# A change to a kernel

A Trainium2 kernel in Tile for eight cores. Each change is traced through the code before it is run; then its result is given, and at the end why.

## The inputs

From the reference program:

~~~python
kernel_name = 'mk_vit_tower_d1_tok_img1024_r4_9b05f6'
~~~

The reference program's inputs, by name, type and shape, before any split over the cores:

~~~text
x: bfloat16 [32, 3, 96, 96]
L0_tok_W: bfloat16 [256, 768]
L0_tok_b: bfloat16 [256]
L0_tok_cls_token: bfloat16 [1, 1, 256]
L0_tok_pos_embedding: bfloat16 [1, 37, 256]
L0_attn_Wq: bfloat16 [256, 256]
L0_attn_bq: bfloat16 [256]
L0_attn_Wk: bfloat16 [256, 256]
L0_attn_bk: bfloat16 [256]
L0_attn_Wv: bfloat16 [256, 256]
L0_attn_bv: bfloat16 [256]
L0_attn_Wo: bfloat16 [256, 256]
L0_attn_bo: bfloat16 [256]
L0_attn_gamma: bfloat16 [256]
L0_attn_beta: bfloat16 [256]
L0_ffn_switch_w: bfloat16 [256, 8]
L0_ffn_switch_b: bfloat16 [8]
L0_ffn_w1: bfloat16 [8, 256, 1024]
L0_ffn_b1: bfloat16 [8, 1024]
L0_ffn_w2: bfloat16 [8, 1024, 256]
L0_ffn_b2: bfloat16 [8, 256]
~~~

## The kernel

This version passes the check below.

~~~python
import contextlib
import numpy as np
from concourse import mybir
import concourse.bass as bass
from concourse.libnrt import PhysicalAddress, get_dma_mask_from_physical, logical_to_physical_core_id
BF = mybir.dt.bfloat16
F16 = mybir.dt.float16
F32 = mybir.dt.float32
AL = mybir.AluOpType
AF = mybir.ActivationFunctionType
AX = mybir.AxisListType
NEG = -1e30
CAP = 64
LIM = 64
def input_shard_spec():
    return {"x": (("core_a", "core_b", "hbm"), None, None, None)}
def _consts():
    import ml_dtypes
    cols = {}
    parts = []
    off = 0
    def add(name, a):
        nonlocal off
        full = np.zeros((128, a.shape[1]), np.float32)
        full[: a.shape[0]] = a
        cols[name] = (off, 128, a.shape[1])
        parts.append(full)
        off += a.shape[1]
    p = np.arange(128)
    sel = np.zeros((128, 128))
    for c in range(128):
        t = c % 64
        if t < 37:
            sel[t, c] = 1
            sel[37, c] = 1 if t > 0 else 0
            sel[38, c] = 1 if t == 0 else 0
        else:
            sel[39, c] = 1
    add("sel", sel)
    t = np.arange(37)
    mask = np.zeros((40, 37))
    mask[:37] = np.where(t[None, :] > t[:, None], NEG, 0.0)
    mask[39] = 1.0
    add("mask", mask)
    pads = [q for q in range(128) if q % 64 >= 37]
    negI = np.where((p[:, None] % 64) == t[None, :], -1.0, 0.0)
    blk = ((p[:, None] // 64) == (p[None, :] // 64)) * ((p[:, None] % 64) < 37) * 1.0
    for q, k in zip(pads, range(1, 37)):
        negI[q] = np.where(k > t, NEG, 0.0)
        blk[q] = (p % 64) == k
    add("negI", negI)
    add("blk", blk)
    add("hmask", ((p[:, None] // 16) == np.arange(8)[None, :]) * 1.0)
    add("iota8", np.where((p[:, None] % 64) < 37, np.arange(8)[None, :], -1.0))
    add("tri", (p[:, None] < p[None, :]) * 1.0)
    add("off8", np.tile(np.arange(8)[None, :] * 256.0, (128, 1)))
    add("offr", np.stack([np.arange(8) * 256.0, np.ones(8)]))
    return np.concatenate(parts, 1).astype(ml_dtypes.bfloat16), cols
def kernel(tc, ins, outs):
    nc = tc.nc
    out = outs[0]
    x = ins["x"]
    carr, cidx = _consts()
    cdram = nc.inline_tensor(carr, name="kconsts")
    NS = 8 * CAP
    with contextlib.ExitStack() as st:
        sb = st.enter_context(tc.sbuf_pool(name="sb", bufs=1))
        ps = st.enter_context(tc.psum_pool(name="ps", bufs=7))
        fps = st.enter_context(tc.psum_pool(name="fps", bufs=1))
        def pst(shape, dt=F32):
            n = int(np.prod(shape[1:]))
            t = ps.tile([128, 2048 // (4 if dt == F32 else 2)], dt, name="bank", tag="bank")
            v = t[:, 0:n]
            if len(shape) == 3:
                v = v.rearrange("p (a b) -> p a b", b=shape[2])
            elif len(shape) == 4:
                v = v.rearrange("p (a b c) -> p a b c", b=shape[2], c=shape[3])
            return v
        xa = sb.tile([72, 1536], BF, name="xa")
        nc.sync.dma_start(out=xa[:], in_=x.rearrange("b c (hp ph) w -> (b c hp) (ph w)", ph=16))
        wsb = sb.tile([128, 2, 768], BF, name="wsb")
        nc.scalar.dma_start(out=wsb[:], in_=ins["L0_tok_W"].rearrange("(a p) k -> p a k", p=128))
        nc.scalar.preload_act_table_set("natural_log_exp_and_others")
        cst = sb.tile([128, carr.shape[1]], BF, name="cst")
        nc.sync.dma_start(out=cst[:], in_=cdram[:, :])
        def C(name):
            o, r, w = cidx[name]
            return cst[0:r, o: o + w]
        identt = sb.tile([128, 128], BF, name="identt")
        nc.gpsimd.memset(identt[:], 1.0)
        nc.gpsimd.affine_select(out=identt[:], in_=identt[:], compare_op=AL.is_equal, fill=0.0,
                                base=0, pattern=[[-1, 128]], channel_multiplier=1)
        ident = identt[:]
        zt = sb.tile([128, 512], BF, name="zt")
        nc.vector.memset(zt[:].bitcast(mybir.dt.uint32), 0)
        pos = sb.tile([128, 256], BF, name="pos")
        nc.vector.memset(pos[:].bitcast(mybir.dt.uint32), 0)
        rows = sb.tile([128, 5, 256], BF, name="rows")
        nc.vector.memset(rows[:].rearrange("p a b -> p (a b)").bitcast(mybir.dt.uint32), 0)
        swb = sb.tile([128, 8], BF, name="swb")
        nc.vector.memset(swb[:], 0.0)
        nc.gpsimd.dma_start(out=pos[0:37, :], in_=ins["L0_tok_pos_embedding"][0])
        nc.gpsimd.dma_start(out=pos[37:38, :], in_=ins["L0_tok_b"][:].unsqueeze(0))
        nc.gpsimd.dma_start(out=pos[38:39, :], in_=ins["L0_tok_cls_token"][0])
        wk = sb.tile([128, 2, 256], BF, name="wk")
        wq = sb.tile([128, 2, 256], BF, name="wq")
        wv = sb.tile([128, 2, 256], BF, name="wv")
        wo = sb.tile([128, 2, 256], BF, name="wo")
        for t, n in ((wk, "Wk"), (wq, "Wq"), (wv, "Wv"), (wo, "Wo")):
            nc.sync.dma_start(out=t[:], in_=ins["L0_attn_" + n].rearrange("(a p) k -> p a k", p=128))
        bnat = sb.tile([68, 128], BF, name="bnat")
        nc.gpsimd.dma_start(out=bnat[0:2, :], in_=ins["L0_attn_bq"].rearrange("(a p) -> a p", p=128))
        nc.gpsimd.dma_start(out=bnat[2:4, :], in_=ins["L0_attn_bk"].rearrange("(a p) -> a p", p=128))
        swt = sb.tile([128, 2, 8], BF, name="swt")
        nc.scalar.dma_start(out=swt[:], in_=ins["L0_ffn_switch_w"].rearrange("(a p) k -> p a k", p=128))
        for i, (n, eng) in enumerate((("bv", nc.gpsimd), ("gamma", nc.sync), ("beta", nc.sync), ("bo", nc.sync))):
            eng.dma_start(out=rows[0:1, i, :], in_=ins["L0_attn_" + n][:].unsqueeze(0))
        nc.sync.dma_start(out=bnat[4:68, :], in_=ins["L0_ffn_b1"].rearrange("e (a p) -> (e a) p", p=128))
        b2 = sb.tile([128, 4, 256], BF, name="b2")
        last_small = nc.gpsimd.dma_start(out=swb[0:1, :], in_=ins["L0_ffn_switch_b"][:].unsqueeze(0))
        w1a = sb.tile([128, 8, 2, 1024], BF, name="w1a")
        w2a = sb.tile([128, 8, 8, 256], BF, name="w2a")
        w1 = []
        w2 = []
        nw = 0
        for e in range(8):
            a = w1a[:, e]
            b = w2a[:, e]
            for t, s in ((a, ins["L0_ffn_w1"][e].rearrange("(a p) f -> p a f", p=128)),
                         (b, ins["L0_ffn_w2"][e].rearrange("(a p) d -> p a d", p=128))):
                d = nc.sync.dma_start(out=t, in_=s)
                nw += 1
                if nw == 9:
                    for j in range(2):
                        nc.sync.dma_start(out=b2[64 * j: 64 * j + 64], in_=ins["L0_ffn_b2"].rearrange("(k j) d -> j k d", j=2)[j].partition_broadcast(64))
                if nw == 1:
                    tc.add_manual_dep(d.ins, last_small.ins.name, mybir.DependencyInfo(
                        mybir.DependencyClass.Sync, mybir.DependencyReason.DATA), reason="bulk weights after the small loads")
            w1.append(a)
            w2.append(b)
        epst = sb.tile([128, 1], F32, name="epst")
        nc.vector.memset(epst[:], 1e-5)
        ones = sb.tile([128, 128], BF, name="ones")
        nc.vector.memset(ones[:], 1.0)
        bosh = sb.tile([128, 8], BF, name="bosh")
        bosr = sb.tile([128, 8], BF, name="bosr")
        nc.gpsimd.memset(bosr[:], 0.0)
        xT = sb.tile([128, 6, 4, 64], BF, name="xT")
        nc.vector.memset(xT[:].rearrange("p a b c -> p (a b c)").bitcast(mybir.dt.uint32), 0)
        va = sb.tile([128, 2, 16, 17], BF, name="va")
        nc.gpsimd.memset(va[:], 1.0)
        pT = [[sb.tile([128, 296 + 32], BF, name=f"pT{g}{c}") for c in range(2)] for g in range(2)]
        for g in range(2):
            for c in range(2):
                nc.gpsimd.memset(pT[g][c][:, 296:], 1.0)
        qT = sb.tile([128, 2, 4, 64], BF, name="qT")
        nc.gpsimd.memset(qT[:], 0.0)
        iot = sb.tile([128, NS], F16, name="iot")
        ioti = sb.tile([128, NS], mybir.dt.int32, name="ioti")
        nc.gpsimd.iota(ioti[:], pattern=[[256, 8], [1, CAP]], base=1, channel_multiplier=0)
        nc.gpsimd.tensor_copy(iot[:], ioti[:])
        every = sb.tile([128, 7, 512], BF, name="every")
        hmx = sb.tile([128, 8, 74], BF, name="hmx")
        nc.gpsimd.tensor_copy(hmx[:], C("hmask").unsqueeze(2).to_broadcast((128, 8, 74)))
        nIx = sb.tile([128, 37, 8], BF, name="nIx")
        nc.gpsimd.tensor_copy(nIx[:], C("negI").unsqueeze(2).to_broadcast((128, 37, 8)))
        fbank = fps.tile([128, 512], F32, name="fbank")
        def fill(n, w=512):
            for _ in range(n):
                nc.tensor.matmul(fbank[:, 0:w], zt[:, 0:128], zt[:, 0:w], start=True, stop=True)
        DVE = mybir.EngineType.DVE
        st.enter_context(tc.manual_schedule(engines={
            mybir.EngineType.PE, mybir.EngineType.DVE, mybir.EngineType.Activation}))
        fill(6)
        xav = xa[:].rearrange("p (h ph wp pw) -> p h ph wp pw", h=2, ph=8, wp=6)
        xap = sb.tile([72, 2, 6, 8, 16], BF, name="xap")
        for h in range(2):
            nc.vector.tensor_copy(xap[:, h], xav[:, h].rearrange("p ph wp pw -> p wp ph pw"))
        xps = []
        for h in range(2):
            p = pst([128, 3, 4, 36])
            pv = p.rearrange("p c b (hp wp) -> p b c hp wp", wp=6)
            for wp in range(6):
                nc.tensor.matmul(pv[:, :, :, :, wp], xap[:, h, wp].rearrange("p a b -> p (a b)"), ident[0:72, 0:72], start=True, stop=True)
            xps.append(p)
        xTv = xT[:].rearrange("p (c h) b t -> p h c b t", h=2)
        nc.scalar.copy(xTv[:, 0, :, :, 1:37], xps[0])
        nc.vector.tensor_copy(xTv[:, 1, :, :, 1:37], xps[1])
        wT = sb.tile([128, 2, 6, 128], BF, name="wT")
        wTv = wT[:].rearrange("p e k c -> p k e c")
        for kh in range(2):
            p = pst([128, 3, 2, 128], BF)
            for k in range(3):
                for ec in range(2):
                    nc.tensor.transpose(p[:, k, ec, :], wsb[:, ec, (3 * kh + k) * 128: (3 * kh + k) * 128 + 128], ident)
            if kh == 0:
                nc.scalar.copy(wTv[:, 0:3], p)
            else:
                nc.vector.tensor_copy(wTv[:, 3:6], p)
        LN = {}
        def rstd(mv, name):
            ln = sb.tile([128, 1], F32, name=name + "ln")
            nc.scalar.activation(ln[:], mv[:, 1:2], AF.Ln, bias=epst[:, 0:1])
            LN[name] = ln
            rs = sb.tile([128, 1], F32, name=name + "rs")
            nc.scalar.activation(rs[:], ln[:], AF.Exp, scale=-0.5)
            return rs
        def stats(src, name):
            s6 = sb.tile([128, 6], F32, name=name + "s6")
            nc.vector.bn_stats(s6[:], src)
            mv = sb.tile([128, 2], F32, name=name + "mv")
            nc.vector.bn_aggr(mv[:], s6[:])
            return mv, rstd(mv, name)
        hb = sb.tile([128, 2, 256], F32, name="hb")
        hs = [sb.tile([128, 256], F32, name=f"hs{g}") for g in range(2)]
        xnT = sb.tile([128, 2, 256], BF, name="xnT")
        h2 = sb.tile([128, 2, 256], BF, name="h2")
        h2T = sb.tile([128, 2, 256], BF, name="h2T")
        xn2 = sb.tile([128, 2, 256], BF, name="xn2")
        onehot = sb.tile([128, 2, 8], BF, name="onehot")
        prob = sb.tile([128, 2], F32, name="prob")
        kb = sb.tile([128, 2, 8, 4, 64], BF, name="kb")
        nc.gpsimd.memset(kb[:].rearrange("p c h i t -> p (c h i) t")[:, :, 37:64], 0.0)
        kT = sb.tile([128, 2, 148], BF, name="kT")
        gb = sb.tile([128, 512], F32, name="gb")
        swbb = sb.tile([128, 8], F32, name="swbb")
        bcol = sb.tile([128, 68], F32, name="bcol")
        bq4 = sb.tile([128, 2], F32, name="bq4")
        wo2 = sb.tile([128, 2, 2, 256], BF, name="wo2")
        swc = sb.tile([128, 2, 2, 8], BF, name="swc")
        G = [dict(), dict()]
        def embed(g):
            G[g]["h"] = pst([128, 256])
            for k in range(6):
                nc.tensor.matmul(G[g]["h"], xT[:, k, 2 * g: 2 * g + 2, :].rearrange("p a b -> p (a b)"),
                                 wT[:, :, k, :], start=(k == 0), stop=False)
            nc.tensor.matmul(G[g]["h"], C("sel"), pos[:], start=False, stop=True)
        def apply1(g):
            mv, rs = G[g]["st"]
            xn = sb.tile([128, 256], BF, name=f"xn{g}")
            nc.vector.tensor_scalar(xn[:], G[g]["h"], mv[:, 0:1], rs[:, 0:1], AL.subtract, AL.mult)
            G[g]["xn"] = xn
        def xt(src, dst, eng=None):
            q = pst([128, 2, 128], BF)
            for c in range(2):
                nc.tensor.transpose(q[:, c, :], src[:, c * 128: c * 128 + 128], ident)
            if eng is None:
                nc.scalar.copy(dst, q)
            else:
                eng.tensor_copy(dst, q)
        def cmp(k, g):
            return xnT[:, k, g * 128: g * 128 + 128].rearrange("p (i t) -> p i t", t=64)[:, :, 0:37]
        def proj(g):
            for n, w in (("K", wk), ("Q", wq)):
                p = pst([128, 2, 74])
                for c in range(2):
                    for k in range(2):
                        nc.tensor.matmul(p[:, c, :], w[:, k, c * 128: c * 128 + 128], cmp(k, g), start=(k == 0), stop=(k == 1))
                G[g][n] = p
        def kev(g):
            for c in range(2):
                nc.scalar.activation(kT[:, c, g * 74: g * 74 + 74], G[g]["K"][:, c, :], AF.Identity, bias=bcol[:, 2 + c: 3 + c])
        def qev(g, c):
            nc.vector.tensor_scalar(qT[:, c, 2 * g: 2 * g + 2, 0:37], G[g]["Q"][:, c, :].rearrange("p (i t) -> p i t", t=37),
                                    0.25, bq4[:, c: c + 1], AL.mult, AL.add)
        def kbld(g, c):
            kk = kT[:, c, g * 74: g * 74 + 74].rearrange("p (i t) -> p i t", t=37)
            hm = hmx[:].rearrange("p h (i t) -> p h i t", t=37)
            n = 6 - 2 * g
            nc.vector.tensor_tensor(kb[:, c, 0:n, 2 * g: 2 * g + 2, 0:37], kk.unsqueeze(1).to_broadcast((128, n, 2, 37)), hm[:, 0:n], AL.mult)
            return nc.gpsimd.tensor_tensor(kb[:, c, n:8, 2 * g: 2 * g + 2, 0:37], kk.unsqueeze(1).to_broadcast((128, 8 - n, 2, 37)), hm[:, n:8], AL.mult)
        def vproj(g):
            p = pst([128, 256])
            for k in range(2):
                nc.tensor.matmul(p, xnT[:, k, g * 128: g * 128 + 128], wv[:, k, :], start=(k == 0), stop=False)
            nc.tensor.matmul(p, ones[:], rows[:, 0, :], start=False, stop=True)
            nc.scalar.copy(va[:, g, :, 0:16], p.rearrange("p (h d) -> p h d", d=16))
        def scores(g, c):
            S = pst([128, 8, 37])
            nc.tensor.matmul(S, C("sel"), C("mask").unsqueeze(1).to_broadcast((128, 8, 37)), start=True, stop=False)
            for j in range(2):
                nc.tensor.matmul(S[64 * j: 64 * j + 64], qT[:, c, 2 * g + j, :], kb[:, c, :, 2 * g + j, 0:37], start=False, stop=True)
            G[g]["S", c] = S
        def scoresT(g, c):
            T = pst([128, 8, 37])
            for h in range(8):
                for j in range(2):
                    nc.tensor.matmul(T[64 * j: 64 * j + 64, h, :], kb[:, c, h, 2 * g + j, :], qT[:, c, 2 * g + j, 0:37], start=(h == 0), stop=False)
            G[g]["T", c] = T
        def smax(g, c):
            m = sb.tile([128, 8], BF, name=f"m{g}{c}")
            nc.vector.tensor_reduce(m[:], G[g]["S", c], AX.X, AL.max)
            D = sb.tile([128, 37, 8], BF, name=f"D{g}{c}")
            nc.vector.tensor_tensor(D[:], m[:].unsqueeze(1).to_broadcast((128, 37, 8)), nIx[:], AL.mult)
            G[g]["D", c] = D
        def sexp(g, c):
            T = G[g]["T", c]
            nc.tensor.matmul(T, C("blk"), G[g]["D", c][:].rearrange("p t h -> p h t"), start=False, stop=True)
            nc.scalar.activation(pT[g][c][:, 0:296], T.rearrange("p a b -> p (a b)"), AF.Exp)
        def pv(g, c):
            if c == 0:
                G[g]["O"] = pst([128, 16, 17])
            O = G[g]["O"]
            for h in range(8):
                hh = c * 8 + h
                for j in range(2):
                    nc.tensor.matmul(O[64 * j: 64 * j + 64, hh, :], pT[g][c][64 * j: 64 * j + 37, h * 37: h * 37 + 64],
                                     va[64 * j: 64 * j + 37, g, hh, :], start=True, stop=True)
        def onorm(g):
            O = G[g]["O"]
            ri = sb.tile([128, 16], F32, name=f"ri{g}")
            nc.vector.reciprocal(ri[:], O[:, :, 16])
            on = sb.tile([128, 16, 16], BF, name=f"on{g}")
            nc.vector.tensor_tensor(on[:], O[:, :, 0:16], ri[:].unsqueeze(2).to_broadcast((128, 16, 16)), AL.mult)
            G[g]["on"] = on
        def oprojT(g):
            q = pst([128, 2, 128], BF)
            for c in range(2):
                nc.tensor.transpose(q[:, c, :], G[g]["on"][:].rearrange("p a b -> p (a b)")[:, c * 128: c * 128 + 128], ident)
            return q
        def oprojC(g, q):
            oT = sb.tile([128, 2, 128], BF, name=f"oT{g}")
            nc.scalar.copy(oT[:], q)
            G[g]["oT"] = oT
        def oproj(g, eng=None):
            oT = sb.tile([128, 2, 128], BF, name=f"oT{g}")
            xt(G[g]["on"][:].rearrange("p a b -> p (a b)"), oT[:], eng)
            G[g]["oT"] = oT
        def wproj(g, i):
            y = pst([128, 256])
            nc.tensor.matmul(y, ones[:], rows[:, 3 + i, :], start=True, stop=False)
            for c in range(2):
                nc.tensor.matmul(y, G[g]["oT"][:, c, :], wo2[:, c, i, :], start=False, stop=(c == 1))
            G[g]["y", i] = y
        def uproj(g):
            u = pst([128, 8])
            nc.tensor.matmul(u, ones[:], bosr[:], start=True, stop=False)
            for c in range(2):
                for i in range(2):
                    nc.tensor.matmul(u, G[g]["oT"][:, c, :], wshl[:, i, c, :], start=False, stop=(c + i == 2))
            G[g]["u"] = u
        yrs = sb.tile([128, 2], F32, name="yrs")
        yln = sb.tile([128, 2], F32, name="yln")
        ysq = sb.tile([128, 2], F32, name="ysq")
        mvt = sb.tile([128, 2, 2], F32, name="mvt")
        mvb = sb.tile([128, 2, 2], F32, name="mvb")
        vbe = sb.tile([128, 2], F32, name="vbe")
        nmb = sb.tile([128, 2], F32, name="nmb")
        hbc = sb.tile([128, 2, 256], F32, name="hbc")
        cov = sb.tile([128, 2], F32, name="cov")
        qq = sb.tile([128, 2], F32, name="qq")
        ln3 = sb.tile([128, 2], F32, name="ln3")
        rs3 = sb.tile([128, 2], F32, name="rs3")
        mean2 = sb.tile([128, 2], F32, name="mean2")
        nb3 = sb.tile([128, 2], F32, name="nb3")
        ub = sb.tile([128, 2, 8], F32, name="ub")
        uv = sb.tile([128, 2, 8], F32, name="uv")
        def one(t, g):
            return t[:, g: g + 1]
        def hbstat(g):
            s6 = sb.tile([128, 6], F32, name=f"hbs6{g}")
            nc.vector.bn_stats(s6[:], hb[:, g, :])
            G[g]["hs6"] = s6
        def hbder():
            for g in range(2):
                nc.vector.bn_aggr(mvb[:, g, :], G[g]["hs6"][:])
            nc.vector.tensor_scalar(nmb[:], mvb[:, :, 0], -2.0 / 256, None, AL.mult)
            nc.vector.tensor_scalar(vbe[:], mvb[:, :, 1], 1e-5, None, AL.add)
        def hbcen(g):
            nc.scalar.activation(hbc[:, g, :], hb[:, g, :], AF.Identity, bias=nmb[:, g: g + 1], scale=2.0 / 256)
        def ysum(g):
            yj = sb.tile([128, 256], F32, name=f"yj{g}")
            nc.scalar.activation(yj[:], G[g]["y", 0], AF.Square, accum_out=one(ysq, g))
        def ylog(g):
            nc.scalar.activation(one(yln, g), one(ysq, g), AF.Ln, bias=epst[:, 0:1], scale=1.0 / 256)
        def yexp(g):
            nc.scalar.activation(one(yrs, g), one(yln, g), AF.Exp, scale=-0.5)
        def tstat(g):
            s6 = sb.tile([128, 6], F32, name=f"ts6{g}")
            nc.vector.bn_stats(s6[:], G[g]["y", 1])
            G[g]["s6"] = s6
        def tcov(g):
            tj = sb.tile([128, 256], F32, name=f"tj{g}")
            nc.vector.scalar_tensor_tensor(tj[:], G[g]["y", 1], 1.0, hbc[:, g, :], AL.mult, AL.mult, accum_out=one(cov, g))
        def taggr(g):
            nc.vector.bn_aggr(mvt[:, g, :], G[g]["s6"][:])
        def varq(g):
            nc.vector.tensor_scalar(one(qq, g), mvt[:, g, 1:2], one(yrs, g), one(cov, g), AL.mult, AL.add)
        def log3(g):
            nc.scalar.activation(one(ln3, g), one(qq, g), AF.Ln, bias=one(vbe, g), scale=one(yrs, g))
        def exp3(g):
            nc.scalar.activation(one(rs3, g), one(ln3, g), AF.Exp, scale=-0.5)
        def meanh(g):
            nc.gpsimd.tensor_scalar(one(mean2, g), mvt[:, g, 0:1], one(yrs, g), mvb[:, g, 0:1], AL.mult, AL.add)
        def uvec(g):
            nc.vector.scalar_tensor_tensor(uv[:, g, :], G[g]["u"], one(yrs, g), ub[:, g, :], AL.mult, AL.add)
        def resid(g):
            nc.vector.scalar_tensor_tensor(h2[:, g, :], G[g]["y", 1], one(yrs, g), hb[:, g, :], AL.mult, AL.add)
        def nbias(g):
            nc.gpsimd.tensor_scalar(one(nb3, g), one(mean2, g), -1.0, one(rs3, g), AL.mult, AL.mult)
        def apply3(g):
            nc.scalar.activation(xn2[:, g, :], h2[:, g, :], AF.Identity, bias=one(nb3, g), scale=one(rs3, g))
        def routeL(g):
            L = sb.tile([128, 8], F32, name=f"L{g}")
            nc.vector.scalar_tensor_tensor(L[:], uv[:, g, :], one(rs3, g), swbb[:], AL.mult, AL.add)
            G[g]["L"] = L
        def routeM(g):
            m8 = sb.tile([128, 8], F32, name=f"m8{g}")
            nc.vector.max(m8[:], G[g]["L"][:])
            G[g]["m8"] = m8
        def routeI(g):
            mi = sb.tile([128, 8], mybir.dt.uint32, name=f"mi{g}")
            nc.vector.max_index(mi[:], G[g]["m8"][:], G[g]["L"][:])
            G[g]["mi"] = mi
        def routeO(g):
            nc.vector.tensor_tensor(onehot[:, g, :], C("iota8"), G[g]["mi"][:, 0:1].to_broadcast((128, 8)), AL.is_equal)
        def rprob(g):
            nm = sb.tile([128, 1], F32, name=f"nm{g}")
            nc.gpsimd.tensor_scalar(nm[:], G[g]["m8"][:, 0:1], -1.0, None, AL.mult)
            ex = sb.tile([128, 8], F32, name=f"ex{g}")
            G[g]["ex"] = ex
            se = sb.tile([128, 1], F32, name=f"se{g}")
            nc.scalar.activation(ex[:], G[g]["L"][:], AF.Exp, bias=nm[:, 0:1], accum_out=se[:, 0:1])
            G[g]["se"] = se
        def rprob2(g):
            nc.vector.reciprocal(prob[:, g: g + 1], G[g]["se"][:])
            nc.gpsimd.tensor_scalar(h2p[:, g, :], h2[:, g, :], G[g]["se"][:, 0:1], None, AL.mult)
        slot = sb.tile([128, 2], F32, name="slot")
        tmp = sb.tile([128, 2, 8], F32, name="tmp")
        Sel = sb.tile([128, 2, NS], BF, name="Sel")
        xsT = sb.tile([128, 2, NS], BF, name="xsT")
        h2p = sb.tile([128, 2, 256], BF, name="h2p")
        H = NS // 2
        def rankmm(g):
            R = pst([128, 8])
            G[g]["R"] = R
            nc.tensor.matmul(R, ones[:], C("offr"), start=True, stop=False)
            nc.tensor.matmul(R, C("tri"), onehot[:, g, :], start=False, stop=(g == 0))
            if g:
                nc.tensor.matmul(R, ones[:], onehot[:, 0, :], start=False, stop=True)
        def rank2(g):
            nc.vector.scalar_tensor_tensor(tmp[:, g, :], G[g]["R"], 1.0, onehot[:, g, :], AL.mult, AL.mult, accum_out=slot[:, g: g + 1])
        CH = ((0, 128), (128, NS))
        def mksel(g, h):
            a, b = CH[h]
            nc.vector.tensor_scalar(Sel[:, g, a: b], iot[:, a: b], slot[:, g: g + 1], None, AL.is_equal)
        XS = {}
        def xsmm(g, h):
            a, b = CH[h]
            if g == 0 and h == 0:
                XS[0] = pst([128, 2, b - a])
            for k in range(2):
                if g == 0 and h:
                    XS[k + 1] = pst([128, b - a])
                nc.tensor.matmul(XS[k + 1] if h else XS[0][:, k, :], xn2[:, g, k * 128: k * 128 + 128], Sel[:, g, a: b],
                                 start=(g == 0 and h + (k == 0) > 0), stop=(g == 1 and h + k > 0))
        def xsev(h):
            a, b = CH[h]
            if h == 0:
                nc.vector.tensor_copy(xsT[:, :, a: b], XS[0])
            else:
                nc.scalar.copy(xsT[:, 0, a: b], XS[1])
                nc.vector.tensor_copy(xsT[:, 1, a: b], XS[2])
        SelT = sb.tile([128, 4, 2, 128], BF, name="SelT")
        gp = st.enter_context(tc.sbuf_pool(name="gp", bufs=3))
        Y = []
        SelTp = {}
        def selTp(ks, g):
            if not SelTp:
                SelTp[0] = pst([128, 4, 256], BF)
            for k in ks:
                nc.tensor.transpose(SelTp[0][:, k, g * 128: g * 128 + 128], Sel[:, g, k * 128: k * 128 + 128], ident)
        def selTev():
            nc.scalar.copy(SelT[:].rearrange("p a b c -> p a (b c)"), SelTp[0])
        def yh2():
            for g in range(2):
                nc.tensor.matmul(Y[g], ident, h2p[:, g, :], start=True, stop=False)
        A = {}
        ring = []
        turn = [0]
        def rbank():
            i = turn[0] % 4
            turn[0] += 1
            if len(ring) < 4:
                ring.append(pst([128, 512]))
            return ring[i]
        def layer1(e):
            p = rbank().rearrange("p (f s) -> p f s", s=CAP)
            for f in range(8):
                for k in range(2):
                    nc.tensor.matmul(p[:, f, :], w1[e][:, k, f * 128: f * 128 + 128], xsT[:, k, e * CAP: e * CAP + CAP],
                                     start=(k == 0), stop=(k == 1))
            z = gp.tile([128, 8, CAP], F32, name="z", tag="z")
            nc.vector.tensor_tensor(z[:], p, bcol[:, 4 + 8 * e: 12 + 8 * e].unsqueeze(2).to_broadcast((128, 8, CAP)), AL.add)
            a = gp.tile([128, 8, CAP], BF, name="a", tag="a", bufs=8)
            nc.scalar.activation(a[:], z[:], AF.Gelu_apprx_tanh)
            A[e] = a
        def layer2(k):
            p = rbank()[:, 0:256]
            for f in range(8):
                for j in range(2):
                    nc.tensor.matmul(p[64 * j: 64 * j + 64], A[2 * k + j][:, f, :], w2[2 * k + j][:, f, :], start=(f == 0), stop=(f == 7))
            yk = gp.tile([128, 256], BF, name="yk", tag="yk", bufs=4)
            nc.vector.tensor_tensor(yk[:], p, b2[:, k, :], AL.add)
            return yk
        def layer2h(k):
            yk = gp.tile([128, 256], BF, name="yk", tag="yk", bufs=4)
            for h in range(2):
                p = rbank()[:, 0:128]
                for f in range(8):
                    for j in range(2):
                        nc.tensor.matmul(p[64 * j: 64 * j + 64], A[2 * k + j][:, f, :], w2[2 * k + j][:, f, h * 128: h * 128 + 128], start=(f == 0), stop=(f == 7))
                nc.vector.tensor_tensor(yk[:, h * 128: h * 128 + 128], p, b2[:, k, h * 128: h * 128 + 128], AL.add)
            return yk
        def combine(k, yk):
            for g in range(2):
                nc.tensor.matmul(Y[g], SelT[:, k, g, :], yk[:], start=False, stop=False)
        def combineh(k, yk, h):
            for g in range(2):
                nc.tensor.matmul(Y[g][:, h * 128: h * 128 + 128], SelT[:, k, g, :], yk[:, h * 128: h * 128 + 128], start=False, stop=(h == 1))
        wsum = sb.tile([128, 3], F32, name="wsum")
        wmean = sb.tile([128, 3], F32, name="wmean")
        swf = sb.tile([128, 2, 8], F32, name="swf")
        sg = sb.tile([128, 2, 2, 8], F32, name="sg")
        sgb = sb.tile([128, 3, 2, 8], BF, name="sgb")
        gcols = sb.tile([128, 6], F32, name="gcols")
        sgc = sb.tile([128, 2, 8], F32, name="sgc")
        pbo = sb.tile([128, 2, 8], BF, name="pbo")
        sghl = sb.tile([128, 2, 2, 8], BF, name="sghl")
        wshl = sb.tile([128, 2, 2, 8], BF, name="wshl")
        bsw = sb.tile([128, 8], F32, name="bsw")
        woT = sb.tile([128, 2, 2, 128], BF, name="woT")
        std1 = sb.tile([128, 2], F32, name="std1")
        def gcol(i):
            return gcols[:, 2 * i: 2 * i + 2].unsqueeze(2).to_broadcast((128, 2, 8))
        embed(0)
        embed(1)
        nc.vector.tensor_reduce(wsum[:, 0:2], wo[:], AX.X, AL.add)
        G[0]["st"] = stats(G[0]["h"], "l10")
        nc.vector.tensor_scalar(wmean[:, 0:2], wsum[:, 0:2], -1.0 / 256, None, AL.mult)
        G[1]["st"] = stats(G[1]["h"], "l11")
        p = pst([128, 68], BF)
        nc.tensor.transpose(p, bnat[:, :], ident[0:68, 0:68])
        pg = pst([128, 512])
        nc.tensor.matmul(pg, ones[:], rows[:, 1:3, :].rearrange("p a b -> p (a b)"), start=True, stop=True)
        p2 = pst([128, 3, 8])
        nc.tensor.matmul(p2[:, 0, :], ones[:], swb[:], start=True, stop=True)
        for c in range(2):
            nc.tensor.matmul(p2[:, 1, :], ones[:], swt[:, c, :], start=(c == 0), stop=(c == 1))
        for i in range(3):
            for c in range(2):
                nc.tensor.matmul(p2[:, 2, 2 * i + c: 2 * i + c + 1], rows[:, 1 + i, c * 128: c * 128 + 128], identt[:, 0:1], start=True, stop=True)
        pw = pst([128, 2, 2, 128], BF)
        for d in range(2):
            for c in range(2):
                nc.tensor.transpose(pw[:, d, c, :], wo[:, c, d * 128: d * 128 + 128], ident)
        apply1(0)
        nc.scalar.copy(hs[0][:], G[0]["h"])
        xt(G[0]["xn"], xnT[:, :, 0:128])
        nc.vector.tensor_copy(bcol[:], p)
        apply1(1)
        nc.scalar.copy(hs[1][:], G[1]["h"])
        nc.vector.tensor_scalar(bq4[:], bcol[:, 0:2], 0.25, None, AL.mult)
        nc.vector.tensor_copy(swbb[:], p2[:, 0, :])
        nc.vector.scalar_tensor_tensor(swf[:], p2[:, 1:2, :].to_broadcast((128, 2, 8)), -1.0 / 256, swt[:], AL.mult, AL.add)
        nc.vector.tensor_copy(gcols[:], p2[:, 2, 0:6])
        nc.vector.tensor_copy(woT[:], pw)
        nc.vector.tensor_tensor(sg[:, 0], swf[:], gcol(0), AL.mult)
        nc.vector.tensor_tensor(sg[:, 1], swf[:], gcol(1), AL.mult)
        nc.vector.tensor_copy(sgb[:, 0:2], sg[:])
        nc.vector.tensor_tensor(sgb[:, 2], sg[:, 1], sgb[:, 1], AL.subtract)
        fill(1)
        proj(0)
        kev(0)
        xt(G[1]["xn"], xnT[:, :, 128:256])
        nc.scalar.copy(gb[:], pg)
        qev(0, 0)
        kbld(0, 0)
        qev(0, 1)
        kbld(0, 1)
        vproj(0)
        proj(1)
        pm = pst([128, 2, 8])
        for i in range(3):
            for c in range(2):
                nc.tensor.matmul(pm[:, min(i, 1), :], ones[:], sgb[:, i, c, :], start=(c == 0 and i < 2), stop=(c == 1 and i != 1))
        kev(1)
        nc.vector.scalar_tensor_tensor(sgc[:], pm[:, 0:1, :].to_broadcast((128, 2, 8)), -1.0 / 256, sg[:, 0], AL.mult, AL.add)
        nc.vector.tensor_copy(bsw[:], pm[:, 1, :])
        nc.gpsimd.tensor_copy(sghl[:, 0], sgc[:])
        nc.gpsimd.tensor_tensor(sghl[:, 1], sgc[:], sghl[:, 0], AL.subtract)
        for g in range(2):
            nc.scalar.activation(std1[:, g: g + 1], LN[f"l1{g}"][:], AF.Exp, scale=0.5)
        scores(0, 0)
        scoresT(0, 0)
        smax(0, 0)
        qev(1, 0)
        scores(0, 1)
        kbld(1, 0)
        scoresT(0, 1)
        for c in range(2):
            nc.scalar.activation(wo2[:, c, 0, :], wo[:, c, :], AF.Identity, bias=wmean[:, c: c + 1])
        smax(0, 1)
        qev(1, 1)
        last_kb = kbld(1, 1)
        nc.gpsimd.tensor_tensor(pbo[:], sgc[:], gcol(2), AL.mult)
        nc.gpsimd.tensor_copy(swc[:, :, 0, :], swf[:])
        nc.gpsimd.tensor_tensor(swc[:, :, 1, :], swf[:], swc[:, :, 0, :], AL.subtract)
        for c in range(2):
            nc.gpsimd.tensor_tensor(wo2[:, c, 1, :], wo2[:, c, 0, :], gb[:, 0:256], AL.mult)
        for g in range(2):
            last_hb = nc.gpsimd.tensor_tensor(hb[:, g, :], hs[g][:], gb[:, 256:512], AL.add)
            if g == 0:
                tc.add_manual_dep(last_hb.ins, last_kb.ins.name, mybir.DependencyInfo(
                    mybir.DependencyClass.NoSync, mybir.DependencyReason.DATA), reason="keys first")
        fill(1, 256)
        sexp(0, 0)
        vproj(1)
        bj = sb.tile([1, 256], F32, name="bj")
        nc.scalar.activation(bj[:], rows[0:1, 3, :], AF.Identity, scale=-1.0 / 256, accum_out=wmean[0:1, 2:3])
        nc.scalar.activation(rows[0:1, 3, :], rows[0:1, 3, :], AF.Identity, bias=wmean[0:1, 2:3])
        last_row = nc.gpsimd.tensor_tensor(rows[0:1, 4, :], rows[0:1, 3, :], gb[0:1, 0:256], AL.mult)
        ms = nc.gpsimd.memset(every[:].rearrange("p a b -> p (a b)").bitcast(mybir.dt.uint32), 0)
        for z in (last_hb, last_row):
            tc.add_manual_dep(ms.ins, z.ins.name, mybir.DependencyInfo(
                mybir.DependencyClass.NoSync, mybir.DependencyReason.DATA), reason="clear the landing area when Pool is idle")
        scores(1, 0)
        fill(1, 256)
        sexp(0, 1)
        smax(1, 0)
        scoresT(1, 0)
        pv(0, 0)
        scores(1, 1)
        sexp(1, 0)
        pv(0, 1)
        hbstat(0)
        hbstat(1)
        hbder()
        smax(1, 1)
        scoresT(1, 1)
        pc = pst([128, 5, 8])
        for g in range(2):
            for c in range(2):
                for i in range(2):
                    nc.tensor.matmul(pc[:, 2 + g, :], xnT[:, c, g * 128: g * 128 + 128], swc[:, c, i, :], start=(c + i == 0), stop=(c + i == 2))
        fill(1, 256)
        hbcen(0)
        sexp(1, 1)
        onorm(0)
        pv(1, 0)
        hbcen(1)
        fill(1, 192)
        oproj(0)
        pv(1, 1)
        for c in range(2):
            for d in range(2):
                for i in range(2):
                    nc.tensor.matmul(pc[:, c, :], woT[:, d, c, :], sghl[:, i, d, :], start=(d + i == 0), stop=(d + i == 2))
        for c in range(2):
            nc.tensor.matmul(pc[:, 4, :], ones[:], pbo[:, c, :], start=(c == 0), stop=(c == 1))
        wproj(0, 0)
        ysum(0)
        ylog(0)
        onorm(1)
        nc.vector.tensor_copy(wshl[:, 0], pc[:, 0:2, :])
        nc.vector.tensor_copy(bosr[0:1, :], pc[0:1, 4, :])
        nc.vector.tensor_copy(bosh[:], pc[:, 4, :])
        nc.vector.tensor_tensor(wshl[:, 1], pc[:, 0:2, :], wshl[:, 0], AL.subtract)
        nc.vector.tensor_tensor(bosr[32:33, :], pc[32:33, 4, :], bosh[32:33, :], AL.subtract)
        for g in range(2):
            nc.vector.scalar_tensor_tensor(ub[:, g, :], pc[:, 2 + g, :], std1[:, g: g + 1], bsw[:], AL.mult, AL.add)
        fill(1)
        q1 = oprojT(1)
        wproj(0, 1)
        yexp(0)
        oprojC(1, q1)
        uproj(0)
        fill(1)
        tstat(0)
        tcov(0)
        taggr(0)
        wproj(1, 0)
        wproj(1, 1)
        uproj(1)
        fill(9)
        varq(0)
        uvec(0)
        resid(0)
        meanh(0)
        ysum(1)
        ylog(1)
        yexp(1)
        log3(0)
        exp3(0)
        tstat(1)
        tcov(1)
        taggr(1)
        varq(1)
        log3(1)
        meanh(1)
        exp3(1)
        routeL(0)
        nbias(0)
        resid(1)
        nbias(1)
        uvec(1)
        apply3(0)
        routeM(0)
        routeL(1)
        routeI(0)
        apply3(1)
        routeM(1)
        routeO(0)
        rankmm(0)
        routeI(1)
        fill(1)
        rank2(0)
        routeO(1)
        rankmm(1)
        mksel(0, 0)
        mksel(0, 1)
        rank2(1)
        xsmm(0, 0)
        selTp([0], 0)
        xsmm(0, 1)
        mksel(1, 0)
        xsmm(1, 0)
        mksel(1, 1)
        selTp([1], 0)
        xsmm(1, 1)
        rprob(0)
        rprob(1)
        nc.scalar.preload_act_table_set("gelu_apprx_tanh_and_others")
        xsev(0)
        xsev(1)
        cnt = pst([128, 8])
        for g in range(2):
            nc.tensor.matmul(cnt, ones[:], onehot[:, g, :], start=(g == 0), stop=(g == 1))
        def overflow():
            n_most = nc.values_load(most[0:1, 0:1], min_val=0, max_val=148)
            with tc.If(n_most > LIM):
                over = sb.tile([128, 2, 8], F32, name="over")
                for g in range(2):
                    nc.vector.tensor_scalar(over[:, g, :], C("off8"), -1.0, slot[:, g: g + 1], AL.mult, AL.add)
                    nc.vector.scalar_tensor_tensor(over[:, g, :], over[:, g, :], float(LIM), onehot[:, g, :], AL.is_gt, AL.mult)
                fz = sb.tile([128, 2, 256], F32, name="fz")
                nc.vector.memset(fz[:], 0.0)
                fa = sb.tile([128, 8, 256], BF, name="fa")
                fx = sb.tile([128, 2, 256], BF, name="fx")
                fp = [pst([128, 256]) for _ in range(3)]
                for g in range(2):
                    for k in range(2):
                        nc.tensor.matmul(fp[k][:, 0:128], xn2[:, g, k * 128: k * 128 + 128], ident, start=True, stop=True)
                        nc.vector.tensor_copy(fx[:, k, g * 128: g * 128 + 128], fp[k][:, 0:128])
                with tc.For_i(0, 8, 1) as e:
                    for f in range(8):
                        p = fp[f % 2]
                        for k in range(2):
                            nc.tensor.matmul(p, w1a[:, bass.ds(e, 1), k, f * 128: f * 128 + 128].rearrange("p o f -> p (o f)"),
                                             fx[:, k, :], start=(k == 0), stop=(k == 1))
                        nc.scalar.activation(fa[:, f, :], p, AF.Gelu_apprx_tanh, bias=bcol[:, bass.ds(4 + 8 * e + f, 1)])
                    for g in range(2):
                        q = fp[2]
                        for f in range(8):
                            nc.tensor.matmul(q, fa[:, f, g * 128: g * 128 + 128],
                                             w2a[:, bass.ds(e, 1), f, :].rearrange("p o d -> p (o d)"), start=(f == 0), stop=(f == 7))
                        nc.vector.scalar_tensor_tensor(fz[:, g, :], q, over[:, g, bass.ds(e, 1)], fz[:, g, :], AL.mult, AL.add)
                fo = sb.tile([128, 2, 256], BF, name="fo")
                for g in range(2):
                    nc.vector.tensor_copy(fo[:, g, :], fz[:, g, :])
                    nc.tensor.matmul(Y[g], ident, fo[:, g, :], start=False, stop=False)
        layer1(0)
        most = sb.tile([128, 1], mybir.dt.int32, name="most")
        nc.vector.tensor_reduce(most[:], cnt, AX.X, AL.max)
        layer1(1)
        rprob2(0)
        rprob2(1)
        layer1(2)
        layer1(3)
        layer1(4)
        layer1(5)
        layer1(6)
        layer1(7)
        selTp([2, 3], 0)
        selTp([0, 1, 2, 3], 1)
        Y += [pst([128, 256]) for g in range(2)]
        yh2()
        y0 = layer2(0)
        selTev()
        y1 = layer2(1)
        y2 = layer2(2)
        y3 = layer2h(3)
        combine(0, y0)
        combine(1, y1)
        combine(2, y2)
        overflow()
        combineh(3, y3, 0)
        combineh(3, y3, 1)
        ob = sb.tile([128, 2, 256], BF, name="ob")
        nc.scalar.activation(ob[:, 0, :], Y[0], AF.Identity, scale=prob[:, 0:1])
        nc.vector.tensor_scalar(ob[:, 1, :], Y[1], prob[:, 1:2], None, AL.mult)
        ov = out.rearrange("(r g j) t d -> t j (r g) d", g=2, j=2)
        obf = ob[:].rearrange("p g d -> p (g d)")
        for j in range(2):
            (nc.sync if j == 0 else nc.scalar).dma_start(out=ov[:, j, 0:2], in_=ob[64 * j: 64 * j + 37])
        with tc.collective(replica_groups=[list(range(8))], shared_outs=[every[:]], sems=2) as cc:
            near, far = cc.sems
            for arm in tc.SwitchCoreId([mybir.EngineType.Pool]):
                node = arm.node_id_4
                rank = arm.logical % 8
                root = arm.logical - rank
                phys = [logical_to_physical_core_id(root + r, node, trn_type="TRN2") for r in range(8)]
                masks = [get_dma_mask_from_physical(phys[r], phys[0]) for r in range(8)]
                if rank == 0:
                    cc.wait_entry_barrier(synchronizes=[every[:]])
                    cc.wait_inc(near, 2 * sum(bin(m).count("1") for m in masks[1:4]), acquire=[every[:, 0:3]])
                    cc.wait_inc(far, 2 * sum(bin(m).count("1") for m in masks[4:8]), acquire=[every[:, 3:7]])
                else:
                    to = PhysicalAddress.from_phys(phys[0], node_id=node)
                    for j in range(2):
                        cc.remote_dma(every[64 * j: 64 * j + 37, rank - 1, :], obf[64 * j: 64 * j + 37], remote_sem=near if rank < 4 else far,
                                      pid=to.pnc, routing_id=to.rid, dma_engine_mask=masks[rank])
        for a, b in ((0, 3), (3, 7)):
            for j in range(2):
                (nc.sync if j == 0 else nc.scalar).dma_start(out=ov[:, j, 2 + 2 * a: 2 + 2 * b],
                                                             in_=every[64 * j: 64 * j + 37, a: b].rearrange("p r (g d) -> p (r g) d", g=2))
~~~

## The check

Each version is built for the chip and then run in the instruction-level simulator with its race detector on. The run must end, and the outputs must be finite and agree with the reference within bounds. A version can fail by a data race, a semaphore race, a deadlock, NaN or inf, wrong values, a read of memory that it has not written, or a refusal by the build. The simulator fills memory that was never written with NaN and refuses most reads of bytes that still belong to an earlier tile. Tile gives a tile its slot at its first write; tiles of one tag take their slots in the order in which the code first writes them, while other ready work may be reordered; a deadlock over slots is found when the kernel is built.

## Change 1, to the kernel above

~~~diff
--- before.py
+++ after.py
@@ -123,21 +123,19 @@
         w1 = []
         w2 = []
         nw = 0
-        for e in range(8):
-            a = w1a[:, e]
-            b = w2a[:, e]
-            for t, s in ((a, ins["L0_ffn_w1"][e].rearrange("(a p) f -> p a f", p=128)),
-                         (b, ins["L0_ffn_w2"][e].rearrange("(a p) d -> p a d", p=128))):
-                d = nc.sync.dma_start(out=t, in_=s)
+        for t, n in ((w1a, "w1"), (w2a, "w2")):
+            for e in range(8):
+                d = nc.sync.dma_start(out=t[:, e], in_=ins["L0_ffn_" + n][e].rearrange("(a p) f -> p a f", p=128))
                 nw += 1
-                if nw == 9:
+                if nw == 8:
                     for j in range(2):
                         nc.sync.dma_start(out=b2[64 * j: 64 * j + 64], in_=ins["L0_ffn_b2"].rearrange("(k j) d -> j k d", j=2)[j].partition_broadcast(64))
                 if nw == 1:
                     tc.add_manual_dep(d.ins, last_small.ins.name, mybir.DependencyInfo(
                         mybir.DependencyClass.Sync, mybir.DependencyReason.DATA), reason="bulk weights after the small loads")
-            w1.append(a)
-            w2.append(b)
+        for e in range(8):
+            w1.append(w1a[:, e])
+            w2.append(w2a[:, e])
         epst = sb.tile([128, 1], F32, name="epst")
         nc.vector.memset(epst[:], 1e-5)
         ones = sb.tile([128, 128], BF, name="ones")
@@ -563,6 +561,8 @@
         nc.vector.tensor_scalar(bq4[:], bcol[:, 0:2], 0.25, None, AL.mult)
         nc.vector.tensor_copy(swbb[:], p2[:, 0, :])
         nc.vector.scalar_tensor_tensor(swf[:], p2[:, 1:2, :].to_broadcast((128, 2, 8)), -1.0 / 256, swt[:], AL.mult, AL.add)
+        nc.gpsimd.tensor_copy(swc[:, :, 0, :], swf[:])
+        nc.gpsimd.tensor_tensor(swc[:, :, 1, :], swf[:], swc[:, :, 0, :], AL.subtract)
         nc.vector.tensor_copy(gcols[:], p2[:, 2, 0:6])
         nc.vector.tensor_copy(woT[:], pw)
         nc.vector.tensor_tensor(sg[:, 0], swf[:], gcol(0), AL.mult)
@@ -579,7 +579,14 @@
         qev(0, 1)
         kbld(0, 1)
         vproj(0)
+        px = pst([128, 2, 8])
+        for c in range(2):
+            for i in range(2):
+                nc.tensor.matmul(px[:, 0, :], xnT[:, c, 0: 128], swc[:, c, i, :], start=(c + i == 0), stop=(c + i == 2))
         proj(1)
+        for c in range(2):
+            for i in range(2):
+                nc.tensor.matmul(px[:, 1, :], xnT[:, c, 128: 256], swc[:, c, i, :], start=(c + i == 0), stop=(c + i == 2))
         pm = pst([128, 2, 8])
         for i in range(3):
             for c in range(2):
@@ -589,6 +596,8 @@
         nc.vector.tensor_copy(bsw[:], pm[:, 1, :])
         nc.gpsimd.tensor_copy(sghl[:, 0], sgc[:])
         nc.gpsimd.tensor_tensor(sghl[:, 1], sgc[:], sghl[:, 0], AL.subtract)
+        xsw = sb.tile([128, 2, 8], F32, name="xsw")
+        nc.scalar.copy(xsw[:], px)
         for g in range(2):
             nc.scalar.activation(std1[:, g: g + 1], LN[f"l1{g}"][:], AF.Exp, scale=0.5)
         scores(0, 0)
@@ -604,8 +613,6 @@
         qev(1, 1)
         last_kb = kbld(1, 1)
         nc.gpsimd.tensor_tensor(pbo[:], sgc[:], gcol(2), AL.mult)
-        nc.gpsimd.tensor_copy(swc[:, :, 0, :], swf[:])
-        nc.gpsimd.tensor_tensor(swc[:, :, 1, :], swf[:], swc[:, :, 0, :], AL.subtract)
         for c in range(2):
             nc.gpsimd.tensor_tensor(wo2[:, c, 1, :], wo2[:, c, 0, :], gb[:, 0:256], AL.mult)
         for g in range(2):
@@ -638,12 +645,7 @@
         hbder()
         smax(1, 1)
         scoresT(1, 1)
-        pc = pst([128, 5, 8])
-        for g in range(2):
-            for c in range(2):
-                for i in range(2):
-                    nc.tensor.matmul(pc[:, 2 + g, :], xnT[:, c, g * 128: g * 128 + 128], swc[:, c, i, :], start=(c + i == 0), stop=(c + i == 2))
-        fill(1, 256)
+        fill(1)
         hbcen(0)
         sexp(1, 1)
         onorm(0)
@@ -652,15 +654,17 @@
         fill(1, 192)
         oproj(0)
         pv(1, 1)
+        fill(1)
+        wproj(0, 0)
+        ysum(0)
+        ylog(0)
+        pc = pst([128, 5, 8])
         for c in range(2):
             for d in range(2):
                 for i in range(2):
                     nc.tensor.matmul(pc[:, c, :], woT[:, d, c, :], sghl[:, i, d, :], start=(d + i == 0), stop=(d + i == 2))
         for c in range(2):
             nc.tensor.matmul(pc[:, 4, :], ones[:], pbo[:, c, :], start=(c == 0), stop=(c == 1))
-        wproj(0, 0)
-        ysum(0)
-        ylog(0)
         onorm(1)
         nc.vector.tensor_copy(wshl[:, 0], pc[:, 0:2, :])
         nc.vector.tensor_copy(bosr[0:1, :], pc[0:1, 4, :])
@@ -668,8 +672,8 @@
         nc.vector.tensor_tensor(wshl[:, 1], pc[:, 0:2, :], wshl[:, 0], AL.subtract)
         nc.vector.tensor_tensor(bosr[32:33, :], pc[32:33, 4, :], bosh[32:33, :], AL.subtract)
         for g in range(2):
-            nc.vector.scalar_tensor_tensor(ub[:, g, :], pc[:, 2 + g, :], std1[:, g: g + 1], bsw[:], AL.mult, AL.add)
-        fill(1)
+            nc.gpsimd.tensor_scalar(ub[:, g, :], xsw[:, g, :], std1[:, g: g + 1], None, AL.mult)
+            nc.gpsimd.tensor_tensor(ub[:, g, :], ub[:, g, :], bsw[:], AL.add)
         q1 = oprojT(1)
         wproj(0, 1)
         yexp(0)
~~~

### Trace

**Step 1. The hunks in order.**
- Weights: all eight `w1a[:, e]` loads, then all eight `w2a[:, e]`. The `b2` loads follow load 8. `w1` and `w2` are filled in a separate loop.
- The two Pool writes of `swc` move up to directly behind `swf`.
- New bank tile `px` [128,2,8], written in two groups around `proj(1)`.
- New SBUF tile `xsw`, copied from `px` on ScalarE after `kev(1)`.
- The old `swc` writes are removed.
- The `pc[:, 2 + g, :]` matmuls are removed, and `fill(1, 256)` becomes `fill(1)`.
- `pc` is created after `wproj(0, 0)`, `ysum(0)`, `ylog(0)`; a `fill(1)` is added before `wproj`.
- `ub` is computed by two Pool instructions from `xsw`, `std1`, `bsw`; the `fill(1)` before `oprojT(1)` is removed.

**Step 2. Weight loads.** Does one rearrange string fit both tensors? For w1, each expert is [256,1024], so `(a p) f -> p a f` gives [128,2,1024], the shape of `w1a[:, e]`. For w2, each expert is [1024,256] and gives [128,8,256], the shape of `w2a[:, e]`. Trips: nw=1 is w1 of expert 0 and takes the dependency on `last_small`; nw=8 is w1 of expert 7 and issues both halves of `b2`; nw=16 is w2 of expert 7. Every slice is loaded once and both `b2` halves are written. `last_small` is a Pool DMA that depends on nothing from SP, so the edge cannot close a cycle. The names `a`, `b`, `s` from the old loop are not read later at kernel level: the closing loop binds `a, b` itself, and the helpers bind their own.

**Step 3. Early `swc`.** Who writes the source first? `nc.vector.scalar_tensor_tensor(swf[:], ...)` stands immediately above. `swf` is not rewritten afterwards, since the `sg` lines only read it. The residual `swc[:, :, 1, :]` reads `swc[:, :, 0, :]`, a Pool result read by Pool. The Trainium skill's GPSIMD page warns that consecutive Pool instructions are no barrier between cores, but here each partition reads its own partition's bytes, and Tile tracks the dependence as well. All operands are in SBUF. The old writers are gone, so nothing overwrites `swc` after PE has read it.

**Step 4. `px` arithmetic and flags.** In group 0, (c,i) runs (0,0) start, (0,1), (1,0), (1,1) with stop at sum 2. Then `proj(1)` writes other banks, then group 1 does the same into columns 8..15. The second start clears the written-bits of the whole bank, quadrants included; the Trainium skill's PSUM page says that such a start clears bits and not data. Is group 0 still open then? No: its fourth matmul was issued before `proj(1)`, and nothing adds to columns 0..7 afterwards. Data survives until the copy.

Operands: `xnT[:, c, 0: 128]` is written by `xt(G[0]["xn"], ...)`, and `xnT[:, c, 128: 256]` by `xt(G[1]["xn"], ...)`, both earlier in the code than `vproj(0)`. K is 128, M is 128, N is 8. Both operands are bf16.

**Step 5. Slots of tag "bank", seven of them.** PE, DVE and ScalarE run in code order, so what matters at each first write is how many older tiles still have an accessor later in the code.
- `px`: V0 and the older tiles (K0, Q0, the transpose bank, `pg`) have their last readers earlier. 0 live.
- K1: `px` live. Q1: `px`, K1. `pm`: `px`, K1, Q1; four with itself.
- S00: `kev(1)`, the readers of `pm` and `nc.scalar.copy(xsw[:], px)` are earlier; Q1 alone is live.
- T00: Q1, S00. S01: Q1, T00. T01: Q1, T00, S01.
- V1: T01. S10: T01. T10: nothing older. O0: T10. S11: O0, T10. T11: O0.
- O1: `onorm(0)` is earlier, so nothing older. The bank of `oproj(0)`: O1.
- y00: O1 is read by `onorm(1)` later, so 1 live. `pc`: O1 only, because `ysum(0)` precedes it.
- q1: all `pc` readers are earlier. y01: q1. u0: y01.
- y10: y01, u0. y11: y01, u0, y10. u1: y01, u0, y10, y11; five with itself.

The maximum is five of seven, so no slot wait reaches forward in code.

**Step 6. Can Pool form a cycle with PE?** PE at `px` now waits for `swc`. `swc` needs `swf`, which needs `p2` from PE, earlier than `px`, and `swt` by DMA. Nothing in that chain lies behind `px`. Pool may be reordered, but the NoSync edges there (`last_hb` after `last_kb`, `ms` after `last_hb` and `last_row`) do not name the `swc` writes. The keys for `scores(0, 0)` come from Pool and depend on `kT`, which is earlier too. No loop is found.

**Step 7. `xsw` and `ub`.** `nc.scalar.copy(xsw[:], px)` reads a [128,2,8] view into a tile of the same shape, fp32. Both groups are earlier on PE, so columns 0..15 are all written. Then Pool: `tensor_scalar(ub, xsw, std1[:, g: g + 1], None, AL.mult)` reads SBUF with a [P,1] fp32 scalar. `std1` is written by the Exp loop that follows the copy. Next `tensor_tensor(ub, ub, bsw)` works in place, with identical input and output patterns, partition for partition; `bsw` comes from `nc.vector.tensor_copy(bsw[:], pm[:, 1, :])`. Does Pool touch PSUM, which the Trainium skill's PSUM page forbids? `xsw`, `std1`, `ub`, `bsw` all come from `sb.tile`, so no. The value is the old product plus bias: (xn·swc)·std1 + bsw, with one more fp32 rounding at most. The reader `uvec` comes later.

**Step 8. `pc` without columns 16..31.** Remaining reads are `pc[:, 0:2, :]`, `pc[0:1, 4, :]`, `pc[:, 4, :]`, `pc[32:33, 4, :]`. Is one of them left unwritten? Row c=0 starts at d=0,i=0 and ends at sum 2; c=1 likewise; row 4 starts at c=0 and ends at c=1. Groups follow each other and none is reopened. Rows 2 and 3 are neither written nor read. Inputs `woT`, `sghl`, `pbo` have earlier writers. `wproj(0, 0)`, now ahead of it, uses `rows[:, 3, :]`, `wo2[:, c, 0, :]` and `oT`, none derived from `pc`. `wshl` and `bosr` still precede `uproj(0)`.

**Step 9. Fills, space, neighbours.** `fill` writes only `fbank` with start and stop, and nobody reads it; `zt` is set at the top. `xsw` costs 64 bytes per partition, small growth. On DVE, the two `ub` instructions leave the queue with no later DVE instruction depending on their place except `uvec`, which Tile makes wait for Pool.

**Step 10. Weighing.** No fault was met. The riskiest new access is PE reading `swc` at `px`, long before its former place; it is closed by the moved Pool lines directly after `swf`. Second is `px` being kept open across `proj(1)`; it is closed by group 0 being complete, and by at most four banks live there. The forecast is that this version passes.

Verdict before the run: it passes the check (chance of passing: 93 in 100).

### Result

The version passed the check.

## Why change 1 passed

A near version read memory that it had not written, or went out of bounds:

~~~text
concourse.bass_interp.WorkerFailure: Worker process crashed during simulation: 1 (exit code 1), 2 (exit code 1), 3 (exit code 1), 4 (exit code 1), 5 (exit code 1), 6 (exit code 1), 7 (exit code 1), 8 (exit code 1)
Worker 1 raised RuntimeError: Attempt to read data for sbuf tensor swc_256 (id: 56) accessed memory that's uninitialized
(The other workers' errors are in this exception's `raised`, and on stderr.)
~~~

From that version to this one:

~~~diff
--- before.py
+++ after.py
@@ -562,4 +562,6 @@
         nc.vector.tensor_copy(swbb[:], p2[:, 0, :])
         nc.vector.scalar_tensor_tensor(swf[:], p2[:, 1:2, :].to_broadcast((128, 2, 8)), -1.0 / 256, swt[:], AL.mult, AL.add)
+        nc.gpsimd.tensor_copy(swc[:, :, 0, :], swf[:])
+        nc.gpsimd.tensor_tensor(swc[:, :, 1, :], swf[:], swc[:, :, 0, :], AL.subtract)
         nc.vector.tensor_copy(gcols[:], p2[:, 2, 0:6])
         nc.vector.tensor_copy(woT[:], pw)
@@ -612,6 +614,4 @@
         last_kb = kbld(1, 1)
         nc.gpsimd.tensor_tensor(pbo[:], sgc[:], gcol(2), AL.mult)
-        nc.gpsimd.tensor_copy(swc[:, :, 0, :], swf[:])
-        nc.gpsimd.tensor_tensor(swc[:, :, 1, :], swf[:], swc[:, :, 0, :], AL.subtract)
         for c in range(2):
             nc.gpsimd.tensor_tensor(wo2[:, c, 1, :], wo2[:, c, 0, :], gb[:, 0:256], AL.mult)
~~~

The change brings the reader of `swc` forward. `nc.tensor.matmul(px[:, 0, :], xnT[:, c, 0: 128], swc[:, c, i, :], ...)` now stands between `vproj(0)` and `proj(1)`, whereas in the passing kernel PE read `swc` only at `pc`, after `scoresT(1, 1)`. Its two Pool writers used to stand after `last_kb = kbld(1, 1)`.

The near version left them there, behind the new matmuls in the code. The message names the outcome: `swc_256` "accessed memory that's uninitialized", in worker 1; all eight workers crashed, and the other seven errors are not printed here. Tile builds dependencies from accesses in code order, so a read with no earlier write has no producer to wait for. That rule comes from the language; the message shows its effect. The likely reader is the first `px` matmul, as the message does not name the instruction.

The version that passed puts `nc.gpsimd.tensor_copy(swc[:, :, 0, :], swf[:])` and the subtract directly behind the write of `swf`. Both halves then have a writer before `px`, and `swf` has one before them.

The rest holds by the code. Group 0 of `px` is finished before group 1's start clears the bank's bits, and by the Trainium skill's PSUM page a start clears bits and not data. Pool's `ub` operands come from `sb.tile`. Nothing about a chip run is shown: not run.

The trace in hindsight. Step 3 decided it, with step 10 naming the same access: both moved Pool lines stand before the `px` matmuls, and the near run confirms that this order was the risk.

Step 6 is false in one place: "The keys for `scores(0, 0)` come from Pool". In `kbld`, `n = 6 - 2 * g` gives 6 for g = 0, so DVE writes heads 0 to 5 and Pool writes heads 6 and 7. The conclusion that no cycle exists does not depend on it.

The slot recount of step 5 holds for the tiles it lists, `px` to `u1`: four live with `pm`, five with `u1`, of seven. Its maximum of five is not that of the whole kernel: in the unchanged tail `SelTp[0]`, the four `ring` banks and the two `Y` banks make seven of seven when `Y[1]` is first written, which still fits. The pass settles the doubts about a slot cycle and about `px` staying open across `proj(1)`, for the simulator.

To carry over. When a change moves a matmul ahead of its old place in a Tile kernel, check that each operand's writers also stand earlier in the code, since a read placed before its writer gets no dependency on it.
